# A change to a kernel

A Trainium2 kernel in raw Bass. Each change is traced through the code before it is run; then its result is given, and at the end why.

## The inputs

The reference program's inputs, by name, type and shape:

~~~text
x: float32 [12500, 256]
src: int32 [212500]
dst: int32 [212500]
L0_gnn_W: float32 [8, 256, 32]
L0_gnn_a_src: float32 [8, 32, 1]
L0_gnn_a_dst: float32 [8, 32, 1]
L0_ffn_Wr: float32 [256, 8]
L0_ffn_br: float32 [8]
L0_ffn_W1: float32 [8, 256, 256]
L0_ffn_b1: float32 [8, 256]
L0_ffn_g1: float32 [8, 256]
L0_ffn_be1: float32 [8, 256]
L0_ffn_m1: float32 [8, 256]
L0_ffn_v1: float32 [8, 256]
L0_ffn_W2: float32 [8, 256, 256]
L0_ffn_b2: float32 [8, 256]
L0_ffn_g2: float32 [8, 256]
L0_ffn_be2: float32 [8, 256]
L0_ffn_m2: float32 [8, 256]
L0_ffn_v2: float32 [8, 256]
L0_ffn_Wo: float32 [8, 256, 256]
L0_ffn_bo: float32 [8, 256]
L1_gnn_weight: float32 [512, 256]
L1_gnn_bias: float32 [256]
L1_ffn_gate_w: float32 [256, 8]
L1_ffn_gate_b: float32 [8]
L1_ffn_w1: float32 [8, 256, 1024]
L1_ffn_b1: float32 [8, 1024]
L1_ffn_w2: float32 [8, 1024, 256]
L1_ffn_b2: float32 [8, 256]
~~~

## The kernel

This version passes the check below. Parts that the changes do not touch are left out, as marked.

~~~python
import math
from contextlib import ExitStack
import concourse.bass as bass
from concourse import mybir
FP32 = mybir.dt.float32
BF16 = mybir.dt.bfloat16
F32R = mybir.dt.float32r
I32 = mybir.dt.int32
U32 = mybir.dt.uint32
ALU = mybir.AluOpType
ACT = mybir.ActivationFunctionType
AX = mybir.AxisListType
ADD, SUB, MUL, MAX, MIN = ALU.add, ALU.subtract, ALU.mult, ALU.max, ALU.min
REDUCE_MAX = bass.bass_isa.ReduceOp.max
P = 128
N = 12500
D = 256
KB = D // P
# ... lines 19 to 21 left out
NX = 8
LN_EPS, BN_EPS, ATT_EPS = 1e-5, 1e-3, 1e-10
LEAK = 0.2
NT = -(-N // P)
# ... lines 26 to 28 left out
NG = NT // GT
assert NG * GT == NT and NG % 2 == 0
ET = -(-E // P)
ETAIL = E - (ET - 1) * P
RB = -(-ET // P)
CH = 6
HT = CH // 2
CE = CH * P
RING = 4
MINC = 2
PADR = -(-(CE * (MINC + RING) + P) // P)
EROWS = RB * P + PADR
NOWHERE = 1 << 14
VT = 128
HUGE = 1e30
NA = D + H
NV = NA + 1
ND = 2 * H + 1
# ... lines 47 to 53 stand in the diff
FILL = -(-NX * SLOTS // (NT // GM * P))
XW = 2 * D + 2
# ... lines 56 to 62 stand in the diff
        def sem(ctx, name, pool_dma=False):
            if pool_dma:
                return top.enter_context(nc.semaphore(name))
            one = ctx.enter_context(nc.semaphore(name))
            of_phase.append(one)
            return one
        of_phase = []
        def phase(program, *args):
            with ExitStack() as ctx:
                program(nc, *args, ctx, sem, sbuf, psum)
                with nc.Block() as block:
                    @block.gpsimd
                    def _(gp):
                        for one in of_phase:
                            gp.sem_clear(one)
                of_phase.clear()
        def sbuf(ctx, name, shape, dt=FP32):
            return ctx.enter_context(nc.sbuf_tensor(name, shape, dt))
        def psum(ctx, name, shape=(P, 512), dt=FP32):
            return ctx.enter_context(nc.psum_tensor(name, list(shape), dt))
        k = {}
        k["void"] = scratch["void"]
        k["void_rows"] = iter(range(VOID))
        k["ident"] = sbuf(top, "ident", [P, P])
# ... lines 87 to 101 left out
def first_turn(eng, k, one, count=1):
    for _ in range(count):
        n = next(k["void_rows"])
        eng.dma_start(k["void"][n:n + 1, :], k["ident"][0:1, 0:16]).then_inc(one, 16)
def prepare(nc, a, k, scratch, ctx, sem, sbuf, psum):
# ... lines 107 to 125 left out
    row = sbuf(ctx, "visit_row", [1, 2 * P])
# ... lines 127 to 131 left out
    ps = psum(ctx, "ps_p")
    def s_(name):
        return sem(ctx, "p_" + name)
    padded, loaded, consts, floats, turned = map(s_, ("padded", "loaded", "consts", "floats", "turned"))
    reduced, written, spread, dve, tiles_ok = map(s_, ("reduced", "written", "spread", "dve", "tiles_ok"))
    listed, span_ok = map(s_, ("listed", "span_ok"))
    fetched = [sem(ctx, f"p_fetched{i}", pool_dma=True) for i in range(2)]
    full = RB * P * P
    with nc.Block() as block:
        @block.gpsimd
        def _(gp):
# ... lines 143 to 148 left out
            gp.memset(k["ident"][:, :], 0.0).then_inc(consts, 1)
# ... lines 150 to 158 left out
            for i in range(2):
                gp.indirect_dma_start(out=edge_i[:, i, :], out_offset=None,
                                      in_=scratch["dst_p"].rearrange("(r c) -> r c", c=P),
                                      in_offset=bass.IndirectOffsetOnAxis(ap=tiles_i[:, i:i + 1], axis=0)).then_inc(fetched[i], 16)
        @block.sync
        def _(sp):
            sp.wait_ge(padded, 4)
            r = ET - 1 - (RB - 1) * P
            for name in ("dst", "src"):
                e = a[name]
                sp.dma_start(raw[name][:, 0:RB - 1, :],
                             e[0:(RB - 1) * P * P].rearrange("(b r c) -> r b c", r=P, c=P)).then_inc(loaded, 16)
                sp.dma_start(raw[name][0:r, RB - 1, :],
                             e[(RB - 1) * P * P:(ET - 1) * P].rearrange("(r c) -> r c", c=P)).then_inc(loaded, 16)
                sp.dma_start(raw[name][r:r + 1, RB - 1, 0:ETAIL],
                             e[(ET - 1) * P:E].rearrange("(r c) -> r c", r=1)).then_inc(loaded, 16)
            sp.wait_ge(loaded, 96)
# ... lines 176 to 184 left out
            for i, to in enumerate((lows, highs)):
                sp.dma_start(to[:, :], ends_d[i:i + 1, :].to_broadcast([P, RB * P])).then_inc(spread, 16)
            sp.wait_ge(listed, 64)
        @block.vector
        def _(v):
            n = [0]
            def step(ins):
                n[0] += 1
                ins.then_inc(dve, 1)
                v.wait_ge(dve, n[0])
            v.wait_ge(loaded, 96)
            nc.vector.tensor_copy(dst_f[:, :, :], raw["dst"][:, :, :]).then_inc(floats, 1)
            v.wait_ge(floats, 1)
            nc.vector.tensor_reduce(ends[:, 0, :], dst_f[:, :, :], AX.X, MIN).then_inc(reduced, 1)
            nc.vector.tensor_reduce(ends[:, 1, :], dst_f[:, :, :], AX.X, MAX).then_inc(reduced, 1)
# ... lines 200 to 240 left out
        def _(pe):
            pe.wait_ge(consts, 8)
            pe.wait_ge(span_ok, 1)
            nc.tensor.transpose(ps[0:1, 0:P], span[:, 0:1], k["ident"][:, :])
            nc.tensor.transpose(ps[0:1, P:2 * P], span[:, 1:2], k["ident"][:, :]).then_inc(turned, 1)
def project_attention(nc, a, k, scratch, ctx, sem, sbuf, psum):
# ... lines 247 to 257 left out
    xT = [sbuf(ctx, f"xT1_{i}", [P, D]) for i in range(2)]
    gmax = [sbuf(ctx, f"gmax{i}", [P, H]) for i in range(2)]
    zb = sbuf(ctx, "shift_z", [P, NT, H])
    ps_t = [psum(ctx, f"ps1_t{i}") for i in range(2)]
    ps_h = [psum(ctx, f"ps1_h{i}") for i in range(2)]
    w_in = sem(ctx, "a_w_in")
# ... lines 264 to 274 left out
    xT_ok = sem(ctx, "a_xT")
    prod = sem(ctx, "a_prod")
    h_ok = sem(ctx, "a_h_ok")
# ... lines 278 to 282 left out
    passed = sem(ctx, "a_passed")
# ... lines 284 to 287 left out
        for par in range(2):
            body(NG - 2 + par, NG // 2 - 1, par, par == 1)
    def rows(dram, g, n=GT):
        return dram[bass.ds(g * (GT * P), n * P), :].rearrange("(t p) f -> p t f", p=P)
    with nc.Block() as block:
        @block.sync
        def _(sp):
# ... lines 295 to 299 left out
            def load(g, i, par, last):
                sp.wait_ge(x_free[par], i * 16 + 16)
                if not last:
                    sp.dma_start(xg[par][:, :, :], rows(a["x"], g)).then_inc(x_in[par], 16)
                else:
                    sp.dma_start(xg[par][:, 0:GT - 1, :], rows(a["x"], g, GT - 1)).then_inc(x_in[par], 16)
                    sp.wait_ge(x_in[par], 16 * (i + 1))
                    sp.dma_start(xg[par][0:TAIL, GT - 1, :], a["x"][(NT - 1) * P:N, :]).then_inc(x_in[par], 16)
            groups(sp, load)
        @block.vector
        def _(v):
# ... lines 311 to 348 left out
        def _(gp):
# ... lines 350 to 361 left out
        def _(pe):
# ... lines 363 to 388 left out
        def _(s):
# ... lines 390 to 415 left out
def hold(eng, passed):
    eng.sem_inc(passed, 1)
class Gather:
    def __init__(self, nc, k, scratch, table, width, tag, ctx, sem, sbuf):
        self.nc, self.k, self.scratch, self.table, self.tag = nc, k, scratch, table, tag
        self.rows = sbuf(ctx, f"{tag}_ring", [P, RING * CH, width])
# ... lines 422 to 425 left out
        self.ready = sem(ctx, f"{tag}_ready")
        self.free = sem(ctx, f"{tag}_free")
        self.passed = sem(ctx, f"{tag}_passed")
    def stage(self, sp):
        k, g_ = self.k, self
        def chunk(g, e0):
            sp.wait_ge(g_.free, g + 1)
            for to, name in ((g_.src, "src_p"), (g_.dst, "dst_p")):
                sp.dma_start(to[:, bass.ds(g % RING, 1), :].rearrange("p x c -> p (x c)"),
                             g_.scratch[name][bass.ds(e0, CE)].rearrange("(p c) -> p c", c=CH)).then_inc(g_.staged, 16)
            sp.wait_ge(g_.staged, g * 32 + 32)
        done = sp.alloc_register(f"{g_.tag}_sp_done")
        edge = sp.alloc_register(f"{g_.tag}_sp_edge")
        sp.reg_mov(done, 0)
        with sp.Fori(0, NT) as n:
            count = sp.value_load(k["visits"][0:1, bass.ds(n + VT, 1)], min_val=MINC, max_val=ET)
# ... lines 442 to 471 left out
def node_tiles(eng, k, name, start, first_chunk, chunk, end):
    done = eng.alloc_register(name)
    eng.reg_mov(done, 0)
    def tile(n, par, half):
        count = eng.value_load(k["visits"][0:1, bass.ds(n + VT, 1)], min_val=MINC, max_val=ET)
        start(n, par)
        first_chunk(0 if half is None else eng.snap(done, min_val=1, max_val=NT * ET), n, par, half)
# ... lines 479 to 487 left out
    end(eng.snap(done, min_val=1, max_val=NT * ET), 1)
def node_numbers(nc, k, v, node_no, nodes_ok, passed):
    for par in range(2):
        nc.vector.tensor_scalar(node_no[par][:, :], k["iota"][:, :], float((par - 2) * P), None, ADD).then_inc(nodes_ok, 1)
    def start(n, par):
        v.wait_ge(nodes_ok, n + 1)
        nc.vector.tensor_scalar(node_no[par][:, :], node_no[par][:, :], float(2 * P), None, ADD).then_inc(nodes_ok, 1)
        v.wait_ge(nodes_ok, n + 3)
        hold(v, passed)
# ... lines 497 to 504 left out
def nothing(*args):
    pass
class Split:
    def __init__(self, sbuf, ctx, name, shape):
        self.high = sbuf(ctx, name + "_high", shape, F32R)
        self.low = sbuf(ctx, name + "_low", shape, F32R)
    def lower(self, nc, full, *index):
        high, low = self.at(*index)
        return nc.vector.tensor_tensor(low, full, high.bitcast(FP32), SUB)
    def at(self, *index):
        index = (slice(None),) + index
        return self.high[index], self.low[index]
def products_of(nc, out, pairs):
    steps = [(x, y, i, j) for i, j in ((0, 1), (1, 0), (0, 0)) for x, y in pairs]
    for n, (x, y, i, j) in enumerate(steps):
        last = nc.tensor.matmul(out, x[i], y[j], start=n == 0, stop=n == len(steps) - 1)
    return last
def attention_edges(nc, k, scratch, ctx, sem, sbuf, psum):
# ... lines 523 to 526 left out
    ident = sbuf(ctx, "ea_ident", [P, P], BF16)
    w = sbuf(ctx, "ea_w", [P, CH, H])
    NR = ND + 1
    rows = sbuf(ctx, "ea_rows", [P, NT, NR])
# ... lines 531 to 540 left out
    ps_t = [psum(ctx, f"ea_t{i}") for i in range(2)]
# ... lines 542 to 544 left out
    nodes_ok, S1_ok, T_ok, ST_ok, S2_ok, E_ok, summed = map(s_, ("nodes", "S1_ok", "T_ok", "ST_ok", "S2_ok", "E_ok", "summed"))
# ... lines 546 to 552 left out
    with nc.Block() as block:
        @block.sync
        def _(sp):
            gat.stage(sp)
        @block.gpsimd
        def _(gp):
            gat.gather(gp)
        @block.vector
        def _(v):
# ... lines 562 to 564 left out
            nc.vector.tensor_copy(ident[:, :], k["ident"][:, :]).then_inc(ones_ok, 1)
# ... lines 566 to 616 left out
            def chunk(g, n, par):
                build(g, n, par)
                weigh(g)
                scores(g)
                release(g)
# ... lines 622 to 626 left out
        def _(pe):
# ... lines 628 to 630 left out
            def turn(g):
                for b in range(2):
                    pe.wait_ge(S1_ok, g * 2 + (b + 1))
                    hold(pe, gat.passed)
                    for j in range(HT):
                        last = nc.tensor.matmul(ps_t[b][:, j * P:(j + 1) * P],
                                                half_of(g, b)[:, j:j + 1, :].rearrange("p x n -> p (x n)"), ident[:, :],
                                                start=True, stop=True)
                    last.then_inc(T_ok, 1)
# ... lines 640 to 666 left out
            def chunk(g, n, par):
                turn(g)
                add_up(g, 0, par)
                hand_out(g, n)
                add_up(g, 1, par)
# ... lines 672 to 677 left out
        def _(s):
# ... lines 679 to 684 left out
            def chunk(g, n, par):
                for b in range(2):
                    s.wait_ge(T_ok, g * 2 + (b + 1))
                    nc.scalar.copy(ST[:, b * HT:(b + 1) * HT, :].rearrange("p t n -> p (t n)"), ps_t[b][:, 0:HT * P])\
                        .then_inc(ST_ok, 1)
                s.wait_ge(dl_ok, g + 1)
                nc.scalar.activation(w[:, :, :], lk[:, :, :], ACT.Exp).then_inc(w_ok, 1)
                for b in range(2):
                    s.wait_ge(summed, g * 2 + (b + 3))
                    hold(s, gat.passed)
                    nc.scalar.copy(S2[:, b * HT:(b + 1) * HT, :], half_of(g, b)).then_inc(S2_ok, 1)
                s.wait_ge(w_ok, g + 1)
                nc.scalar.copy(V[:, :, D:NA], w[:, :, :]).then_inc(wV_ok, 1)
# ... lines 698 to 713 left out
def mean_edges(nc, k, scratch, ctx, sem, sbuf, psum):
# ... lines 715 to 723 left out
    with nc.Block() as block:
        @block.sync
        def _(sp):
            gat.stage(sp)
        @block.gpsimd
        def _(gp):
            gat.gather(gp)
        @block.vector
        def _(v):
            start = node_numbers(nc, k, v, node_no, nodes_ok, gat.passed)
            def chunk(g, n, par):
                v.wait_ge(gat.staged, g * 32 + 32)
                for b in range(2):
                    v.wait_ge(summed, g * 2 + (b + 1))
                    incidence(nc, v, gat, S[:, b * HT:(b + 1) * HT, :], node_no, g, b, par).then_inc(S_ok, 1)
# ... lines 739 to 742 left out
        def _(pe):
# ... lines 744 to 748 left out
            def chunk(g, n, par):
                pe.wait_ge(gat.ready, g + 1)
                for b in range(2):
                    pe.wait_ge(S_ok, g * 2 + (b + 1))
                    for j in range(b * HT, (b + 1) * HT):
                        last = nc.tensor.matmul(ps_acc[par][:, 0:D], S[:, j, :],
                                                gat.slot(g, j).rearrange("p x f -> p (x f)"), start=False, stop=False)
                    last.then_inc(summed, 1)
                pe.wait_ge(summed, g * 2 + 4)
                pe.sem_inc(gat.free, 1)
# ... lines 759 to 785 left out
        self.n, self.half, self.par = n, half, par
    def next(self):
        return Group(self.n + 1, self.half + self.par, 1 - self.par)
    def prev(self):
        return Group(self.n - 1, self.half - 1 + self.par, 1 - self.par)
def mixture(nc, a, k, scratch, ctx, sem, sbuf, psum):
# ... lines 792 to 809 left out
    pair = range(2)
# ... lines 811 to 817 left out
    XT = [Split(sbuf, ctx, f"mXT{i}", [P, KB, T2]) for i in pair]
# ... lines 819 to 839 left out
    w_in, bn_in, bn_T, bn_copied, bn_eps, bn_pow, bn_sub, bn_ok = map(s_, (
# ... lines 841 to 845 left out
    T_ok, XT_ok, lg_ps, lg_ok, lm_ok, ls_in, le_ok, ls_ok, lr_ok, wg_ok = map(s_, (
        "T_ok", "XT_ok", "lg_ps", "lg_ok", "lm_ok", "ls_in", "le_ok", "ls_ok", "lr_ok", "wg_ok"))
    wT_ps, wT_ok, bo_ps, acc_ok = map(s_, ("wT_ps", "wT_ok", "bo_ps", "acc_ok"))
    p1_ok, h1_ok, p2_ok, h2_ok, y_ps, y_ok = map(s_, ("p1_ok", "h1_ok", "p2_ok", "h2_ok", "y_ps", "y_ok"))
    T2_ok, XT2_ok, pr_ps, pr_ok = map(s_, ("T2_ok", "XT2_ok", "pr_ps", "pr_ok"))
    x2_out = [s_(f"x2_out{i}") for i in pair]
    passed, filled, fill_ok = map(s_, ("passed", "filled", "fill_ok"))
    h1_high = s_("h1_high")
    W_stage = [s_(f"W_stage{i}") for i in pair]
    W_high, W_low, XT_low, XT2_low, h1_low, h2_low = map(s_, ("W_high", "W_low", "XT_low", "XT2_low", "h1_low", "h2_low"))
# ... lines 856 to 866 left out
    def stage_part(n):
        W, name, e = stages[n]
        return (slice(e, e + 2),) if name else ()
    def rows(dram, q):
        return dram[bass.ds(q.n * T2, T2), :].rearrange("(t p) f -> p t f", p=P)
    with nc.Block() as block:
        @block.sync
        def _(sp):
# ... lines 875 to 878 left out
            def load(q):
                sp.wait_ge(g_free, q.n + 1)
                sp.dma_start(U[q.par][:, :, :], rows(scratch["agg_a"], q)).then_inc(g_in[q.par], 16)
                sp.dma_start(R[q.par][:, :, :], rows(scratch["resid_a"], q)).then_inc(g_in[q.par], 16)
# ... lines 883 to 916 left out
        def _(gp):
# ... lines 918 to 944 left out
        def _(v):
# ... lines 946 to 970 left out
            def low(x, full, ready, at, done):
# ... lines 972 to 1107 left out
        def _(pe):
            pe.wait_ge(bn_in, 160)
            nc.tensor.transpose(psT[:, 0:5 * NB], bn_rows[0][:, :], k["ident"][0:5 * NB, 0:5 * NB]).then_inc(bn_T, 1)
            nc.tensor.transpose(psR[:, 0:5 * NB], bn_rows[1][:, :], k["ident"][0:5 * NB, 0:5 * NB]).then_inc(bn_T, 1)
# ... lines 1112 to 1114 left out
            def turn(q, x, count, done):
                pe.wait_ge(xl_ok, count * GM)
                for b in range(KB):
                    for j in range(GM):
                        last = nc.tensor.transpose(psT[:, b * T2 + j * P:b * T2 + (j + 1) * P], x[:, j, b * P:(b + 1) * P],
                                                   k["ident"][:, :])
                last.then_inc(done, 1)
# ... lines 1122 to 1131 left out
                    last = nc.tensor.transpose(psR[0:NX, j * P:(j + 1) * P], wg[q.par][:, j, :], k["ident"][:, :])
# ... lines 1133 to 1138 left out
            def layer1(q, e):
                pe.wait_ge(h1_ok, q.n * NX + (e + 1))
                for m in range(KB):
                    last = products_of(nc, ps1[e % 2][:, m * T2:(m + 1) * T2],
                                       [(W1.at(e, b, slice(m * P, (m + 1) * P)), XT[q.par].at(b)) for b in range(KB)])
                last.then_inc(p1_ok, 1)
            def layer2(q, e):
                pe.wait_ge(h1_ok, q.n * NX + (e + 1) + 2)
                pe.wait_ge(h2_ok, q.n * NX + (e + 1))
                pe.wait_ge(h1_low, q.n * NX + (e + 3))
                for m in range(KB):
                    last = products_of(nc, ps2[e % 2][:, m * T2:(m + 1) * T2],
                                       [(W2.at(e, b, slice(m * P, (m + 1) * P)), h1[e % 2].at(b)) for b in range(KB)])
                last.then_inc(p2_ok, 1)
# ... lines 1153 to 1204 left out
        def _(s):
# ... lines 1206 to 1215 left out
            def relu(ps, parts, layer, ready, done, lowered, q, e):
                s.wait_ge(ready, q.n * NX + (e + 1))
                s.wait_ge(lowered, q.n * NX + (e + 1))
                for m in range(KB):
                    c = e * KB + m
                    for part in parts:
                        last = nc.scalar.activation(part[:, m, :], ps[e % 2][:, m * T2:(m + 1) * T2], ACT.Relu,
                                                    bias=bn_b[layer][:, c:c + 1], scale=bn_s[layer][:, c:c + 1])
# ... lines 1224 to 1266 left out
def route(nc, a, k, scratch, out, ctx, sem, sbuf, psum):
    pair = range(2)
    Wg = sbuf(ctx, "rWg", [P, KB, NX])
    gb = sbuf(ctx, "rgb", [P, NX])
    bias = sbuf(ctx, "rbias", [P, D])
# ... lines 1272 to 1279 left out
    tok = [sbuf(ctx, f"tok{i}", [P, GT]) for i in pair]
# ... lines 1281 to 1291 left out
    xT = [sbuf(ctx, f"rxT{i}", [P, D]) for i in pair]
# ... lines 1293 to 1295 left out
    first = sbuf(ctx, "rfirst", [P, GT])
# ... lines 1297 to 1303 left out
    ps_t = [psum(ctx, f"r_ps_t{i}") for i in pair]
# ... lines 1305 to 1308 left out
    w_in, const, rdeg_ok, tok_ok = map(s_, ("w_in", "const", "rdeg_ok", "tok_ok"))
# ... lines 1310 to 1313 left out
    st_ok, mv_ok, ve_ok, rs_ok, xl_ok, T_ok, xT_ok, lg_ps = map(s_, (
        "st_ok", "mv_ok", "ve_ok", "rs_ok", "xl_ok", "T_ok", "xT_ok", "lg_ps"))
    dv, le_in, le_ok, oh_ok, cum_ps, slot_ok, pr_ok = map(s_, ("dv", "le_in", "le_ok", "oh_ok", "cum_ps", "slot_ok", "pr_ok"))
    tot_ps, tot_ok, passed = map(s_, ("tot_ps", "tot_ok", "passed"))
    def groups(eng, body):
        for par in range(2):
# ... lines 1320 to 1323 left out
        for par in range(2):
            body(NG - 2 + par, NG // 2 - 1, par, par == 1)
    def rows(dram, g, n=GT):
        return dram[bass.ds(g * (GT * P), n * P), :].rearrange("(t p) f -> p t f", p=P)
    with nc.Block() as block:
        @block.sync
        def _(sp):
# ... lines 1331 to 1333 left out
            def load(g, i, par, last):
                sp.wait_ge(g_free, g + 1)
                sp.dma_start(AG[par][:, :, :], rows(scratch["agg_b"], g)).then_inc(g_in[par], 16)
                sp.dma_start(TP[par][:, :, :], rows(scratch["top_b"], g)).then_inc(g_in[par], 16)
                sp.dma_start(X2[par][:, :, :], rows(scratch["x2"], g)).then_inc(g_in[par], 16)
            groups(sp, load)
        @block.gpsimd
        def _(gp):
# ... lines 1342 to 1351 left out
            def body(g, i, par, last):
# ... lines 1353 to 1366 left out
                for j in range(GT):
                    gp.indirect_dma_start(out=scratch["buf"], out_offset=bass.IndirectOffsetOnAxis(ap=slot_i[par][:, j:j + 1], axis=0),
                                          in_=XR[par][:, j, :], in_offset=None,
                                          bounds_check=NX * SLOTS - 1, oob_is_err=False).then_inc(sent[par], 16)
            gp.wait_ge(w_in, 48)
# ... lines 1372 to 1375 left out
        def _(v):
# ... lines 1377 to 1379 left out
            nc.vector.tensor_scalar(rdeg[:, :], k["deg"][:, :], 1.0, None, MAX).then_inc(rdeg_ok, 1)
            for par in pair:
                nc.vector.tensor_scalar(tok[par][:, :], tok_i[:, :], float((par - 2) * GT * P), None, ADD).then_inc(tok_ok, 1)
# ... lines 1383 to 1385 left out
            v.wait_ge(w_in, 48)
            v.wait_ge(tok_ok, 4)
            v.sem_inc(oh_ok, 1)
            def body(g, i, par, last):
                v.wait_ge(g_in[par], i * 48 + 48)
                for j in range(GT):
                    nc.vector.scalar_tensor_tensor(AG[par][:, j, :], AG[par][:, j, :], rdeg[:, bass.ds(g * GT + j, 1)],
                                                   TP[par][:, j, :], MUL, ADD).then_inc(o_ok, 1)
# ... lines 1394 to 1398 left out
                for j in range(GT):
                    nc.vector.scalar_tensor_tensor(XR[par][:, j, D:2 * D], AG[par][:, j, :], rn[par][:, j:j + 1],
                                                   X2[par][:, j, :], MUL, ADD).then_inc(x3_ok, 1)
                v.wait_ge(x3_ok, g * GT + GT)
                v.sem_inc(g_free, 1)
# ... lines 1404 to 1409 left out
                nc.vector.tensor_scalar(tok[par][:, :], tok[par][:, :], float(2 * GT * P), None, ADD).then_inc(pr_ok, 1)
                v.wait_ge(rs_ok, g + 1)
                for j in range(GT):
                    nc.vector.tensor_scalar(XR[par][:, j, 0:D], XR[par][:, j, D:2 * D], mv[par][:, j, 0:1],
                                            rs[par][:, j:j + 1], SUB, MUL).then_inc(xl_ok, 1)
# ... lines 1415 to 1420 left out
                def step(ins):
                    n[0] += 1
                    ins.then_inc(dv, 1)
                    v.wait_ge(dv, g * STEPS + n[0])
# ... lines 1425 to 1428 left out
                nc.vector.tensor_tensor(lg[:, :, :], lg[:, :, :], wide(lm[:, :]), SUB).then_inc(le_in, 1)
# ... lines 1430 to 1433 left out
                step(nc.vector.tensor_reduce(lm[:, :], lg[:, :, :], AX.X, MAX))
                step(nc.vector.tensor_tensor(eq[:, :, :], lg[:, :, :], wide(lm[:, :]), ALU.is_equal))
                step(nc.vector.tensor_tensor(eq[:, :, :], eq[:, :, :], less(), MUL))
                step(nc.vector.tensor_reduce(first[:, :], eq[:, :, :], AX.X, MIN))
                step(nc.vector.tensor_tensor(oh[:, :, :], less(), wide(first[:, :]), ALU.is_equal))
# ... lines 1439 to 1443 left out
                nc.vector.tensor_copy(XR[par][:, :, 2 * D + 1], tok[par][:, :]).then_inc(tok_ok, 1)
                v.wait_ge(cum_ps, g + 1)
                step(nc.vector.tensor_tensor(eq[:, :, :], ps_c[:, 0:GT * NX].rearrange("p (t e) -> p t e", t=GT),
                                             oh[:, :, :], MUL))
                nc.vector.tensor_copy(before_[:, 0, :], before_[:, GT, :]).then_inc(oh_ok, 1)
                step(nc.vector.tensor_reduce(pos[:, :], eq[:, :, :], AX.X, ADD))
                step(nc.vector.tensor_scalar(over[:, :], pos[:, :], float(CAP), float(FAR), ALU.is_ge, MUL))
                step(nc.vector.scalar_tensor_tensor(pos[:, :], pos[:, :], float(NX * SLOTS), over[:, :], ADD, ADD))
                v.wait_ge(tok_ok, g + 5)
                nc.vector.scalar_tensor_tensor(slot_i[par][:, :], first[:, :], float(SLOTS), pos[:, :], MUL, ADD)\
# ... lines 1454 to 1456 left out
            nc.vector.tensor_scalar(cf[:, :], ps_l[0:1, 0:NX], float(CAP), 1.0 / TC, MIN, MUL).then_inc(tot_ok, 1)
            v.wait_ge(tot_ok, 1)
            nc.vector.tensor_scalar(cf[:, :], cf[:, :], 0.5 - 0.5 / TC, None, ADD).then_inc(tot_ok, 1)
            v.wait_ge(tot_ok, 2)
            nc.vector.tensor_scalar(k["chunks"][:, :], cf[:, :], 1.0, None, MAX).then_inc(tot_ok, 1)
        @block.tensor
        def _(pe):
            pe.wait_ge(w_in, 48)
            pe.wait_ge(tok_ok, 4)
            def body(g, i, par, last):
                for j in range(GT + 1):
                    if j < GT:
                        pe.wait_ge(xl_ok, g * GT + (j + 1))
                        if j >= 2:
                            pe.wait_ge(xT_ok, g * GT + (j - 1))
                        for b in range(KB):
                            last_i = nc.tensor.transpose(ps_t[j % 2][:, b * P:(b + 1) * P],
                                                         XR[par][:, j, b * P:(b + 1) * P], k["ident"][:, :])
                        last_i.then_inc(T_ok, 1)
                    if j:
                        pe.wait_ge(xT_ok, g * GT + j)
                        for b in range(KB):
                            last_i = nc.tensor.matmul(ps_l[:, (j - 1) * NX:j * NX], xT[(j - 1) % 2][:, b * P:(b + 1) * P],
# ... lines 1480 to 1490 left out
        def _(s):
            s.sem_inc(ss_ok, 1)
            for par in pair:
                first_turn(s, k, x_out[par])
            def body(g, i, par, last):
                for j in range(GT):
                    s.wait_ge(o_ok, g * GT + (j + 1))
                    s.wait_ge(ss_ok, g * GT + (j + 1))
                    nc.scalar.activation(sq[:, :], AG[par][:, j, :], ACT.Square, accum_out=ss[par][:, j:j + 1])\
                        .then_inc(ss_ok, 1)
                s.wait_ge(x3_ok, g * GT + GT)
                if not last:
                    s.dma_start(rows(out, g), XR[par][:, :, D:2 * D]).then_inc(x_out[par], 16)
                else:
                    s.dma_start(rows(out, g, GT - 1), XR[par][:, 0:GT - 1, D:2 * D]).then_inc(x_out[par], 16)
                    s.dma_start(out[(NT - 1) * P:N, :], XR[par][0:TAIL, GT - 1, D:2 * D]).then_inc(x_out[par], 16)
                for j in range(GT):
                    s.wait_ge(T_ok, g * GT + (j + 1))
                    nc.scalar.copy(xT[j % 2][:, :], ps_t[j % 2][:, 0:D]).then_inc(xT_ok, 1)
                s.wait_ge(le_in, g + 1)
                nc.scalar.activation(lg[:, :, :], lg[:, :, :], ACT.Exp).then_inc(le_ok, 1)
            groups(s, body)
            s.wait_ge(x_out[0], 16 * (NG // 2 + 1))
# ... lines 1514 to 1529 stand in the diff
    odd = sbuf(ctx, "xodd", [P, CT, D], I32)
# ... lines 1531 to 1586 stand in the diff
                    gp.indirect_dma_start(out=out, out_offset=bass.IndirectOffsetOnAxis(ap=tok[:, j:j + 1], axis=0),
                                          in_=YR[:, j, :], in_offset=None,
# ... lines 1589 to 1692 stand in the diff
        "L1_gnn_weight", "L1_gnn_bias", "L1_ffn_gate_w", "L1_ffn_gate_b",
        "L1_ffn_w1", "L1_ffn_b1", "L1_ffn_w2", "L1_ffn_b2"]
_SCRATCH = {"tab_a": (NP, NA), "resid_a": (NP, D), "agg_a": (NP, NV), "x2": (NP, D), "top_b": (NP, D),
            "tab_b": (NP, D), "agg_b": (NP, D), "buf": (NT // GM * FILL * P, XW),
            "void": (VOID, 16)}
_INT_SCRATCH = {"src_p": (EROWS * P,), "dst_p": (EROWS * P,)}
def kernel(**inputs):
    import numpy as _np
    import concourse.bacc as _bacc
    from concourse.bass_utils import run_bass_kernel_spmd as _run
    nc = _bacc.Bacc("TRN2", target_bir_lowering=False, num_devices=1)
    arrays, args = {}, {}
    for name in _INS:
        x = _np.ascontiguousarray(inputs[name])
        arrays[f"in_{name}_dram"] = x
        args[name] = nc.dram_tensor(f"in_{name}_dram", x.shape, mybir.dt.from_np(x.dtype), kind="ExternalInput").ap()
    scratch = {n: nc.dram_tensor(n, s, FP32, kind="Internal").ap() for n, s in _SCRATCH.items()}
    scratch.update({n: nc.dram_tensor(n, s, I32, kind="Internal").ap() for n, s in _INT_SCRATCH.items()})
# ... lines 1711 to 1714 left out
~~~

## The check

Each version is built for the chip and then run in the instruction-level simulator with its race detector on. The run must end, and the outputs must be finite and agree with the reference within bounds. A version can fail by a data race, a semaphore race, a deadlock, NaN or inf, wrong values, a read of memory that it has not written, or a refusal by the build. The simulator fills memory that was never written with NaN and refuses most reads of bytes that still belong to an earlier tile. The race detector takes semaphore waits and drains, with what follows from them, as order. Queue order serves between TensorE's matmuls and transposes, except in the row-tile case below; on another engine it does not order a compute instruction's write after an earlier compute instruction's read, whatever the distance. It also counts as data races, when nothing orders them, two engines on one PSUM bank and 32-partition quadrant, reads included; two matmuls from different row tiles of one tiling mode into one bank and quadrant; and two Pool instructions in which different Q7 cores both read or both write the same 16 partitions, the cores being counted from each operand's start partition. A wait on an engine's compute instruction covers its earlier compute instructions. Most reads of SBUF or PSUM bytes last written under another tensor's name are refused, padding included.

## Change 1, to the kernel above

~~~diff
--- before.py
+++ after.py
@@ -47,7 +47,7 @@
 FH = 1024
 FB = FH // P
 CAP = max(1, math.ceil(1.25 * N / NX))
-TC = 512
+TC = 256
 CT = TC // P
 SLOTS = -(-CAP // TC) * TC
 GM = 2
@@ -56,7 +56,7 @@
 FAR = 1 << 16
 BIGGEST = 3.4028234663852886e38
 NN_INF = 1e4
-VOID = 16
+VOID = 24
 def build(nc, a, out, scratch):
     top = ExitStack()
     with top:
@@ -1514,16 +1514,22 @@
             s.wait_ge(x_out[1], 16 * (NG // 2 + 2))
 def experts(nc, a, k, scratch, out, ctx, sem, sbuf, psum):
     pair = range(2)
-    w1 = [sbuf(ctx, f"xw1{i}", [P, KB, FH]) for i in pair]
-    w2 = [sbuf(ctx, f"xw2{i}", [P, FB, D]) for i in pair]
-    b2 = [sbuf(ctx, f"xb2{i}", [P, D]) for i in pair]
+    WF = KB * FH + FB * D
+    PIECES = 8
+    WP = WF // PIECES
+    RH = 4
+    AHEAD = 2
+    stage = [sbuf(ctx, f"xw_stage{i}", [P, WF]) for i in pair]
+    W = [Split(sbuf, ctx, f"xw{i}", [P, WF]) for i in pair]
+    b2 = sbuf(ctx, "xb2", [P, NX, D])
     b1r = sbuf(ctx, "xb1r", [NX * FB, P])
     b1T = sbuf(ctx, "xb1T", [P, NX * FB])
     b1 = [sbuf(ctx, f"xb1{i}", [P, FB]) for i in pair]
     XN = sbuf(ctx, "xXN", [P, CT, D])
-    XB = sbuf(ctx, "xXB", [P, CT, XW - D])
-    xT = sbuf(ctx, "xxT", [P, KB, TC])
-    hid = sbuf(ctx, "xhid", [P, FB, TC])
+    XB = sbuf(ctx, "xXB", [P, 2, CT, XW - D])
+    XT = Split(sbuf, ctx, "xxT", [P, KB, TC])
+    hid = Split(sbuf, ctx, "xhid", [P, RH, TC])
+    hid_full = sbuf(ctx, "xhid_full", [P, RH, TC])
     Y = sbuf(ctx, "xY", [P, CT, D])
     C = sbuf(ctx, "xC", [P, CT, D])
     Z = sbuf(ctx, "xZ", [P, CT, D])
@@ -1531,56 +1537,74 @@
     num = sbuf(ctx, "xnum", [P, CT, D])
     YR = sbuf(ctx, "xYR", [P, CT, D])
     tok = sbuf(ctx, "xtok", [P, CT], I32)
-    ps_t = [psum(ctx, f"x_ps_t{i}") for i in pair]
-    ps_h = [psum(ctx, f"x_ps_h{i}") for i in pair]
-    ps_y = [psum(ctx, f"x_ps_y{i}") for i in pair]
+    ps_t = psum(ctx, "x_ps_t")
+    ps_h = [psum(ctx, f"x_ps_h{i}") for i in range(RH)]
+    ps_y = [psum(ctx, f"x_ps_y{i}") for i in range(CT)]
     def s_(name):
         return sem(ctx, "x_" + name)
-    b_in, b_T, b_ok, bc_ok = map(s_, ("b_in", "b_T", "b_ok", "bc_ok"))
+    b_in, b_T, b_ok, bc_ok, b2_in, blank = map(s_, ("b_in", "b_T", "b_ok", "bc_ok", "b2_in", "blank"))
     w_in = [s_(f"w_in{i}") for i in pair]
-    n_in, n_free, r_in, r_free = map(s_, ("n_in", "n_free", "r_in", "r_free"))
-    T_ok, xT_ok, h_ps, h_ok, y_ps, y_ok = map(s_, ("T_ok", "xT_ok", "h_ps", "h_ok", "y_ps", "y_ok"))
+    W_high, W_low, n_in, r_in, r_free = map(s_, ("W_high", "W_low", "n_in", "r_in", "r_free"))
+    T_ok, xT_high, xT_low = map(s_, ("T_ok", "xT_high", "xT_low"))
+    h_ps, h_ok, h_low, l2_ok, y_ps, y_ok = map(s_, ("h_ps", "h_ok", "h_low", "l2_ok", "y_ps", "y_ok"))
     dv, row_ok, row_free, passed = map(s_, ("dv", "row_ok", "row_free", "passed"))
     sent = sem(ctx, "x_sent", pool_dma=True)
     STEPS = 8
+    MOST = NX * SLOTS // TC + 1
+    def w1_at(par, part, b, m):
+        return W[par].at()[part][:, b * FH + m * P:b * FH + (m + 1) * P]
+    def w2_at(par, part, m):
+        return W[par].at()[part][:, KB * FH + m * D:KB * FH + (m + 1) * D]
+    def piece(x, n):
+        return x[:, n * WP:(n + 1) * WP]
     def all_experts(eng, name, before, chunk, after):
         done = eng.alloc_register(name)
         eng.reg_mov(done, 0)
         row = eng.alloc_register(name + "_row")
-        def one(e, i, par, last):
+        def here():
+            return eng.snap(done, min_val=0, max_val=MOST), eng.snap(row, min_val=0, max_val=(MOST - 2) * TC)
+        def step():
+            eng.reg_add(done, done, 1)
+            eng.reg_add(row, row, TC)
+        def one(e, i, par, left):
             count = eng.value_load(k["chunks"][0:1, bass.ds(e, 1)], min_val=1, max_val=SLOTS // TC)
-            g = eng.snap(done, min_val=0, max_val=NX * SLOTS // TC)
-            before(e, i, par, g)
             eng.reg_mov(row, e * SLOTS)
-            with eng.Fori(0, count):
-                g = eng.snap(done, min_val=0, max_val=NX * SLOTS // TC)
-                chunk(g, eng.snap(row, min_val=0, max_val=(NX * SLOTS // TC - 1) * TC), par)
-                eng.reg_add(done, done, 1)
-                eng.reg_add(row, row, TC)
-            if not last:
-                after(e, i, par, eng.snap(done, min_val=0, max_val=NX * SLOTS // TC))
-        with eng.Fori(0, NX // 2 - 1) as i:
+            before(e, i, par, eng.snap(done, min_val=0, max_val=MOST))
+            chunk(*here(), e, par, left > 0)
+            step()
+            with eng.Fori(1, count):
+                chunk(*here(), e, par, False)
+                step()
+            after(e, i, par, left)
+        with eng.Fori(0, NX // 2 - 2) as i:
             for par in range(2):
-                one(i * 2 + par, i, par, False)
-        for par in range(2):
-            one(NX - 2 + par, NX // 2 - 1, par, True)
+                one(i * 2 + par, i, par, 9)
+        for n in range(4):
+            one(NX - 4 + n, NX // 2 - 2 + n // 2, n % 2, 3 - n)
         return done
     def nothing(*args):
         pass
     with nc.Block() as block:
         @block.sync
         def _(sp):
-            def chunk(g, row, par):
-                rows = scratch["buf"][bass.ds(row, TC), :].rearrange("(t p) f -> p t f", p=P)
-                sp.wait_ge(n_free, g + 1)
-                sp.dma_start(XN[:, :, :], rows[:, :, 0:D]).then_inc(n_in, 16)
+            sp.dma_start(b1r[:, :], a["L1_ffn_b1"].rearrange("e (m p) -> (e m) p", p=P)).then_inc(b_in, 16)
+            sp.dma_start(b2[:, :, :], a["L1_ffn_b2"].rearrange("(x e) d -> x e d", x=1).to_broadcast([P, NX, D])).then_inc(b2_in, 16)
+            first_turn(sp, k, r_in)
+            def rows(row):
+                return scratch["buf"][bass.ds(row, TC), :].rearrange("(t p) f -> p t f", p=P)
+            def chunk(g, row, e, par, first):
+                sp.wait_ge(T_ok, g + 1)
+                sp.dma_start(XN[:, :, :], rows(row)[:, :, 0:D]).then_inc(n_in, 16)
                 sp.wait_ge(r_free, g + 1)
-                sp.dma_start(XB[:, :, :], rows[:, :, D:XW]).then_inc(r_in, 16)
-            all_experts(sp, "x_sp", nothing, chunk, nothing)
+                sp.dma_start(XB[:, bass.ds(g % 2, 1), :, :].rearrange("p x t f -> p (x t) f"), rows(row)[:, :, D:XW]).then_inc(r_in, 16)
+            done = all_experts(sp, "x_sp", nothing, chunk, nothing)
+            g = sp.snap(done, min_val=1, max_val=MOST)
+            sp.wait_ge(T_ok, g + 1)
+            sp.dma_start(XN[:, :, :], rows(0)[:, :, 0:D]).then_inc(n_in, 16)
         @block.gpsimd
         def _(gp):
             gp.sem_inc(row_free, 1)
-            def chunk(g, row, par):
+            def chunk(g, row, e, par, first):
                 gp.wait_ge(row_ok, g + 1)
                 hold(gp, passed)
                 for j in range(CT):
@@ -1589,104 +1613,180 @@
                                           bounds_check=N - 1, oob_is_err=False).then_inc(sent, 16)
                 gp.wait_ge(sent, g * (16 * CT) + 16 * CT)
                 gp.sem_inc(row_free, 1)
-            all_experts(gp, "x_pool", nothing, chunk, nothing)
+            done = all_experts(gp, "x_pool", nothing, chunk, nothing)
+            chunk(gp.snap(done, min_val=1, max_val=MOST), None, None, None, False)
         @block.vector
         def _(v):
+            v.sem_inc(y_ok, 1)
+            nc.vector.memset(Y[:, :, :], 0.0).then_inc(blank, 1)
+            nc.vector.memset(XB[:, 1, :, :], float(FAR)).then_inc(blank, 1)
+            v.wait_ge(b_T, 1)
+            nc.vector.tensor_copy(b1T[:, :], ps_t[:, 0:NX * FB]).then_inc(b_ok, 1)
+            v.wait_ge(blank, 2)
             v.sem_inc(r_free, 1)
-            v.sem_inc(y_ok, 2)
-            v.wait_ge(b_T, 1)
-            nc.vector.tensor_copy(b1T[:, :], ps_t[0][:, 0:NX * FB]).then_inc(b_ok, 1)
-            def before(e, i, par, g):
-                v.wait_ge(w_in[par], i * 48 + 48)
-                hold(v, passed)
-            def chunk(g, row, par):
+            def lower(par, n, ready):
+                v.wait_ge(W_high, ready)
+                high, low = W[par].at()
+                nc.vector.tensor_tensor(piece(low, n), piece(stage[par], n), piece(high, n).bitcast(FP32), SUB).then_inc(W_low, 1)
+            def turned_low(at):
+                v.wait_ge(xT_high, at)
+                nc.vector.tensor_tensor(XT.low[:, :, :], ps_t[:, :].rearrange("p (b t) -> p b t", b=KB),
+                                        XT.high[:, :, :].bitcast(FP32), SUB).then_inc(xT_low, 1)
+            def finish(g):
                 n = [0]
                 def step(ins):
                     n[0] += 1
                     ins.then_inc(dv, 1)
                     v.wait_ge(dv, g * STEPS + n[0])
+                def xb(lo, hi):
+                    return XB[:, bass.ds((g + 1) % 2, 1), :, lo:hi].rearrange("p x t f -> p (x t) f")
                 v.wait_ge(r_in, g * 16 + 16)
-                for j in range(CT):
-                    v.wait_ge(y_ps, g * CT + (j + 1))
-                    nc.vector.tensor_tensor(Y[:, j, :], ps_y[j % 2][:, 0:D], b2[par][:, :], ADD).then_inc(y_ok, 1)
-                v.wait_ge(y_ok, g * CT + CT + 2)
-                step(nc.vector.tensor_tensor(Y[:, :, :], Y[:, :, :], XB[:, :, D:D + 1].to_broadcast([P, CT, D]), MUL))
-                step(nc.vector.tensor_scalar(C[:, :, :], Y[:, :, :], -BIGGEST, BIGGEST, MAX, MIN))
-                step(nc.vector.tensor_tensor(odd[:, :, :], C[:, :, :], Y[:, :, :], ALU.not_equal))
-                step(nc.vector.tensor_tensor(num[:, :, :], Y[:, :, :], Y[:, :, :], ALU.is_equal))
-                step(nc.vector.tensor_scalar(Z[:, :, :], C[:, :, :], -NN_INF, NN_INF, MAX, MIN))
-                step(nc.vector.tensor_tensor(Z[:, :, :], Z[:, :, :], num[:, :, :], MUL))
+                yield step(nc.vector.tensor_tensor(Y[:, :, :], Y[:, :, :], xb(D, D + 1).to_broadcast([P, CT, D]), MUL))
+                yield step(nc.vector.tensor_scalar(C[:, :, :], Y[:, :, :], -BIGGEST, BIGGEST, MAX, MIN))
+                yield step(nc.vector.tensor_tensor(odd[:, :, :], C[:, :, :], Y[:, :, :], ALU.not_equal))
+                yield step(nc.vector.tensor_tensor(num[:, :, :], Y[:, :, :], Y[:, :, :], ALU.is_equal))
+                yield step(nc.vector.tensor_scalar(Z[:, :, :], C[:, :, :], -NN_INF, NN_INF, MAX, MIN))
+                yield step(nc.vector.tensor_tensor(Z[:, :, :], Z[:, :, :], num[:, :, :], MUL))
                 hold(v, passed)
-                step(nc.vector.copy_predicated(C[:, :, :], odd[:, :, :], Z[:, :, :]))
+                yield step(nc.vector.copy_predicated(C[:, :, :], odd[:, :, :], Z[:, :, :]))
                 v.wait_ge(row_free, g + 1)
-                step(nc.vector.tensor_copy(tok[:, :], XB[:, :, D + 1]))
-                nc.vector.tensor_tensor(YR[:, :, :], C[:, :, :], XB[:, :, 0:D], ADD).then_inc(row_ok, 1)
+                step(nc.vector.tensor_copy(tok[:, :], xb(D + 1, D + 2).rearrange("p t f -> p (t f)")))
+                nc.vector.tensor_tensor(YR[:, :, :], C[:, :, :], xb(0, D), ADD).then_inc(row_ok, 1)
                 v.wait_ge(row_ok, g + 1)
                 v.sem_inc(r_free, 1)
-            all_experts(v, "x_dve", before, chunk, nothing)
+                yield
+            for n in range(PIECES):
+                lower(0, n, n + 1)
+            turned_low(1)
+            v.wait_ge(b2_in, 16)
+            def chunk(g, row, e, par, first):
+                last = finish(g)
+                for m in range(FB):
+                    v.wait_ge(h_ok, g * FB + (m + 2))
+                    hold(v, passed)
+                    nc.vector.tensor_tensor(hid.low[:, m % RH, :], hid_full[:, m % RH, :],
+                                            hid.high[:, m % RH, :].bitcast(FP32), SUB).then_inc(h_low, 1)
+                    if first:
+                        lower(1 - par, m, (e + 1) * PIECES + (m + 1))
+                    next(last)
+                turned_low(g + 2)
+                v.wait_ge(y_ps, g + 2)
+                hold(v, passed)
+                for j in range(CT):
+                    ins = nc.vector.tensor_tensor(Y[:, j, :], ps_y[j][:, 0:D], b2[:, bass.ds(e, 1), :].rearrange("p x d -> p (x d)"), ADD)
+                ins.then_inc(y_ok, 1)
+                v.wait_ge(y_ok, g + 2)
+            done = all_experts(v, "x_dve", nothing, chunk, nothing)
+            for _ in finish(v.snap(done, min_val=1, max_val=MOST)):
+                pass
         @block.tensor
         def _(pe):
-            pe.sem_inc(n_free, 1)
+            pe.sem_inc(T_ok, 1)
+            pe.sem_inc(y_ps, 1)
+            pe.sem_inc(l2_ok, RH)
             pe.wait_ge(b_in, 16)
-            nc.tensor.transpose(ps_t[0][:, 0:NX * FB], b1r[:, :], k["ident"][0:NX * FB, 0:NX * FB]).then_inc(b_T, 1)
+            nc.tensor.transpose(ps_t[:, 0:NX * FB], b1r[:, :], k["ident"][0:NX * FB, 0:NX * FB]).then_inc(b_T, 1)
             pe.wait_ge(b_ok, 1)
-            def before(e, i, par, g):
-                pe.wait_ge(w_in[par], i * 48 + 48)
-                hold(pe, passed)
-            def chunk(g, row, par):
-                pe.wait_ge(n_in, g * 16 + 16)
+            def turn(loaded):
+                pe.wait_ge(n_in, loaded)
                 for b in range(KB):
                     for j in range(CT):
-                        last = nc.tensor.transpose(ps_t[b][:, j * P:(j + 1) * P], XN[:, j, b * P:(b + 1) * P], k["ident"][:, :])
-                    last.then_inc(T_ok, 1)
-                pe.wait_ge(T_ok, g * KB + KB)
-                pe.sem_inc(n_free, 1)
-                pe.wait_ge(xT_ok, g * KB + KB)
-                for m in range(FB):
-                    pe.wait_ge(h_ok, g * FB + (m + 1))
-                    for b in range(KB):
-                        last = nc.tensor.matmul(ps_h[m % 2][:, :], w1[par][:, b, m * P:(m + 1) * P], xT[:, b, :],
-                                                start=b == 0, stop=b == KB - 1)
-                    last.then_inc(h_ps, 1)
-                pe.wait_ge(h_ok, g * FB + FB + 2)
+                        last = nc.tensor.transpose(ps_t[:, b * TC + j * P:b * TC + (j + 1) * P], XN[:, j, b * P:(b + 1) * P],
+                                                   k["ident"][:, :])
+                last.then_inc(T_ok, 1)
+            def before(e, i, par, g):
+                pe.wait_ge(W_low, e * PIECES + PIECES)
+                hold(pe, passed)
+            def layer1(par, m):
+                steps = [(x, y, b) for b in range(KB) for x, y in ((0, 1), (1, 0), (0, 0))]
+                for n, (x, y, b) in enumerate(steps):
+                    last = nc.tensor.matmul(ps_h[m % RH][:, 0:TC], w1_at(par, x, b, m), XT.at(b)[y],
+                                            start=n == 0, stop=n == len(steps) - 1)
+                last.then_inc(h_ps, 1)
+            def layer2(g, par, m):
+                pe.wait_ge(h_low, g * FB + (m + 1))
+                if m == 0:
+                    pe.wait_ge(y_ok, g + 1)
+                hold(pe, passed)
                 for j in range(CT):
-                    pe.wait_ge(y_ok, g * CT + (j + 1))
-                    for b in range(FB):
-                        last = nc.tensor.matmul(ps_y[j % 2][:, 0:D], hid[:, b, j * P:(j + 1) * P], w2[par][:, b, :],
-                                                start=b == 0, stop=b == FB - 1)
-                    last.then_inc(y_ps, 1)
+                    for n, (x, y) in enumerate(((0, 1), (1, 0), (0, 0))):
+                        last = nc.tensor.matmul(ps_y[j][:, 0:D], hid.at(m % RH, slice(j * P, (j + 1) * P))[x], w2_at(par, y, m),
+                                                start=m == 0 and n == 0, stop=m == FB - 1 and n == 2)
+                last.then_inc(l2_ok, 1)
+            def chunk(g, row, e, par, first):
+                pe.wait_ge(xT_low, g + 1)
+                hold(pe, passed)
+                for m in range(FB + AHEAD):
+                    if m < FB:
+                        layer1(par, m)
+                    if m == FB - 1:
+                        turn(g * 16 + 32)
+                    if m >= AHEAD:
+                        layer2(g, par, m - AHEAD)
+                pe.wait_ge(l2_ok, g * FB + FB + RH)
+                pe.sem_inc(y_ps, 1)
+            turn(16)
             all_experts(pe, "x_pe", before, chunk, nothing)
         @block.scalar
         def _(s):
-            s.sem_inc(h_ok, 2)
-            s.dma_start(b1r[:, :], a["L1_ffn_b1"].rearrange("e (m p) -> (e m) p", p=P)).then_inc(b_in, 16)
             def load(e, par):
-                s.dma_start(w1[par][:, :, :], a["L1_ffn_w1"][bass.ds(e, 1), :, :].rearrange("x (k p) f -> p (x k) f", p=P))\
-                    .then_inc(w_in[par], 16)
-                s.dma_start(w2[par][:, :, :], a["L1_ffn_w2"][bass.ds(e, 1), :, :].rearrange("x (m p) f -> p (x m) f", p=P))\
-                    .then_inc(w_in[par], 16)
-                s.dma_start(b2[par][:, :], a["L1_ffn_b2"][bass.ds(e, 1), :].to_broadcast([P, D])).then_inc(w_in[par], 16)
+                w1 = stage[par][:, 0:KB * FH].rearrange("p (k f) -> p k f", k=KB)
+                w2 = stage[par][:, KB * FH:WF].rearrange("p (m f) -> p m f", m=FB)
+                s.dma_start(w1, a["L1_ffn_w1"][bass.ds(e, 1), :, :].rearrange("x (k p) f -> p (x k) f", p=P)).then_inc(w_in[par], 16)
+                s.dma_start(w2, a["L1_ffn_w2"][bass.ds(e, 1), :, :].rearrange("x (m p) f -> p (x m) f", p=P)).then_inc(w_in[par], 16)
+            def raise_(par, n):
+                nc.scalar.copy(piece(W[par].high, n), piece(stage[par], n)).then_inc(W_high, 1)
+            def turned_high(at):
+                s.wait_ge(T_ok, at)
+                nc.scalar.copy(XT.high[:, :, :].rearrange("p b t -> p (b t)"), ps_t[:, :]).then_inc(xT_high, 1)
             load(0, 0)
             load(1, 1)
+            s.wait_ge(w_in[0], 32)
+            for n in range(PIECES):
+                raise_(0, n)
+            s.wait_ge(W_low, PIECES)
+            load(2, 0)
             s.wait_ge(b_ok, 1)
+            turned_high(2)
             def before(e, i, par, g):
-                s.wait_ge(h_ok, g * FB + 2)
+                s.wait_ge(h_ok, g * FB + 1)
                 hold(s, passed)
                 nc.scalar.copy(b1[par][:, :], b1T[:, bass.ds(e * FB, FB)]).then_inc(bc_ok, 1)
                 s.wait_ge(bc_ok, e + 1)
-            def chunk(g, row, par):
-                for b in range(KB):
-                    s.wait_ge(T_ok, g * KB + (b + 1))
-                    nc.scalar.copy(xT[:, b, :], ps_t[b][:, :]).then_inc(xT_ok, 1)
+                if par == 0:
+                    s.wait_ge(w_in[1], i * 32 + 32)
+                else:
+                    s.wait_ge(w_in[0], i * 32 + 64)
+                s.wait_ge(y_ps, g + 1)
+                hold(s, passed)
+            def before_last(e, i, par, g):
+                s.wait_ge(h_ok, g * FB + 1)
+                hold(s, passed)
+                nc.scalar.copy(b1[par][:, :], b1T[:, bass.ds(e * FB, FB)]).then_inc(bc_ok, 1)
+                s.wait_ge(bc_ok, e + 1)
+            def start(e, i, par, g):
+                if isinstance(e, int) and e == NX - 1:
+                    before_last(e, i, par, g)
+                else:
+                    before(e, i, par, g)
+            def chunk(g, row, e, par, first):
                 for m in range(FB):
                     s.wait_ge(h_ps, g * FB + (m + 1))
-                    nc.scalar.activation(hid[:, m, :], ps_h[m % 2][:, :], ACT.Relu, bias=b1[par][:, m:m + 1])\
-                        .then_inc(h_ok, 1)
-            def after(e, i, par, g):
-                s.wait_ge(y_ok, g * CT + 2)
-                hold(s, passed)
-                load(e + 2, par)
-            all_experts(s, "x_act", before, chunk, after)
+                    s.wait_ge(l2_ok, g * FB + (m + 1))
+                    hold(s, passed)
+                    for part in (hid.high, hid_full):
+                        ins = nc.scalar.activation(part[:, m % RH, :], ps_h[m % RH][:, 0:TC], ACT.Relu, bias=b1[par][:, m:m + 1])
+                    ins.then_inc(h_ok, 1)
+                    if first:
+                        raise_(1 - par, m)
+                turned_high(g + 3)
+            def after(e, i, par, left):
+                if left > 2:
+                    s.wait_ge(W_low, e * PIECES + 2 * PIECES)
+                    hold(s, passed)
+                    load(e + 3, 1 - par)
+            s.sem_inc(h_ok, 1)
+            all_experts(s, "x_act", start, chunk, after)
 _INS = ["x", "src", "dst", "L0_gnn_W", "L0_gnn_a_src", "L0_gnn_a_dst",
         "L0_ffn_Wr", "L0_ffn_br", "L0_ffn_W1", "L0_ffn_b1", "L0_ffn_g1", "L0_ffn_be1", "L0_ffn_m1", "L0_ffn_v1",
         "L0_ffn_W2", "L0_ffn_b2", "L0_ffn_g2", "L0_ffn_be2", "L0_ffn_m2", "L0_ffn_v2", "L0_ffn_Wo", "L0_ffn_bo",
~~~

### Trace

1. Hunks in order.
   - `TC` goes from 512 to 256, so `CT` is 2. `SLOTS`, the limits on `chunks`, and the row arithmetic follow.
   - `VOID` grows to 24.
   - `experts` buffers: `stage`, `W` as F32R `Split`s, `b2` for all experts, `XB` with two halves, `XT`, `hid` with four slots, `hid_full`.
   - PSUM: one `ps_t`, four `ps_h`, two `ps_y`. New semaphores: `W_high`, `W_low`, `xT_high`, `xT_low`, `h_low`, `l2_ok`, `b2_in`, `blank`.
   - `all_experts` peels the first chunk of each expert and the last four experts.
   - SP takes `b1r`, `b2`, a `first_turn` on `r_in`, and one extra `XN` load. Pool runs one extra chunk.
   - Vector delays `finish` by one chunk. PE interleaves `layer1`, `turn` and `layer2`. Scalar stages weights and raises them to F32R.

2. Sizes. `CAP` is 1954 and `SLOTS` is 8·256 = 2048, as before. The `chunks` formula gives 256/256 + 0.498 = 1.498 for 256 tokens and 1.502 for 257, so rounding to nearest makes it a ceiling; 1954 gives 8.13, hence 8. `MOST` is 65 and the highest row is 14336 + 7·256 = 16128 = `(MOST - 2) * TC`. The row register reaches 16384 only after the last `here()`. These agree.

3. Space. `WF` is 4096 words, 16 KiB. `stage` takes 32 KiB, `W` 64, `b2` 8, the `XT` pair 4, the `hid` pair 8, `hid_full` 4, `XN` 2, `XB` about 4, and six `[P, CT, D]` tensors 12. That is near 139 KiB plus the top tensors, well short of 208. PSUM takes 7 banks of 8. `ps_t` holds `KB * TC` = 512 fp32, exactly one bank.

4. `XN` and `ps_t`. PE raises `T_ok` to 1; SP loads chunk 0; `turn(16)` makes it 2; the turn in chunk g makes it g+3. SP chunk g waits g+1, so `XN` is free. With G chunks, the extra load waits G+1, which the turn in chunk G-2 gives; the last turn waits `(G-1)*16+32` = 16(G+1), the extra load included. Each `n_in` load is issued only after the turn that consumed its predecessor, so one load is in flight. Could the turn overwrite `ps_t` under a reader? PE passed `xT_low >= g+1`, and `turned_low` itself waited on `xT_high`, so both readers have finished, in turn.

5. `XT`. `turned_high(g + 3)` waits on a turn issued after every `layer1` of chunk g; the Trainium skill says matmuls complete in program order, so the old `XT` has been consumed. `turned_low(g + 2)` follows it through `xT_high`. Closed.

6. `ps_h` has no explicit free wait, so is `layer1(4)` early? The preceding pass ran `layer2` for m=1, waiting `h_low >= g*8+2`. The vector instruction behind that waited `h_ok >= g*8+3`, and activation m brings `h_ok` to g*8+m+2, so activations 0 and 1 are complete. Slot 0 is free. At m=7 the same holds for slot 3, and at a chunk boundary `layer2(7)` covers everything.

7. `hid`. Activation m waits `l2_ok >= g*8+m+1`. The initial 4 plus `layer2(m-4)` reaches that number exactly. That `layer2` waited for `h_low` of the same m, so `hid_full` is free as well. PE's final wait, g*8+12, equals 4+8(g+1). `ps_y` is guarded by `y_ok >= g+1` and `y_ps >= g+2`, both starting at 1.

8. Weights. The scalar `start` waits `y_ps >= g+1`, so PE has left `W[1-par]`. For e=5 the wait `w_in[0] >= 128` covers loads 0, 2, 4, 6; for e=6, `w_in[1] >= 128` covers 1, 3, 5, 7. `load(e + 3, 1 - par)` follows `W_low >= e*8+16`, so that stage has been read. e=4 has left 3 and loads 7; later experts load nothing. Each `w_in` semaphore has one expert in flight, and nothing waits on half of it.

9. `finish`. It yields seven times after steps and once at the end, matching the eight `next(last)` calls; `dv` gets 8 increments, equal to `STEPS`. At g=0, `Y` is zeroed and `XB[:, 1]` is `FAR`, both behind `blank >= 2`; `tok` is then out of bounds and Pool skips the rows. Pool's extra chunk pairs with the final `finish(G)`.

10. `XB` and `r_in`. SP issues `first_turn(sp, k, r_in)`, which brings 16. In chunk g it does `sp.wait_ge(r_free, g + 1)` and a load into half g%2 with `.then_inc(r_in, 16)`. Vector's `finish(g)` does `v.wait_ge(r_in, g * 16 + 16)` and later `v.sem_inc(r_free, 1)`. `r_free` starts at 1. The buffer halves are right: chunk 1 writes half 1 after `finish(0)` has read it. Is more than one load in flight on `r_in`?

11. By hand. `r_free` is 1 before `finish(0)` runs, so load 0 may be issued while the void copy is unfinished; `finish(0)` waits 16, and either DMA can supply it. Then `finish(0)` makes `r_free` 2 having waited for 16 only, not for load 0, and SP issues load 1. Now `finish(1)` waits 32, meaning void copy plus load 0, while load 1 also increments `r_in`. In general load g needs `finish(g-1)`, which waited g·16, covering loads up to g-2; loads g-1 and g can be together in flight.

12. Does another path order load g-1 before load g? SP never waits on `r_in`, and its `T_ok` wait concerns `XN`. Both loads are issued from SP, but the Trainium skill's DMA page says completion is not FIFO per issuing engine, and that with two DMAs in flight on one semaphore a wait can pass before the earlier data has landed; it asks for one semaphore per in-flight slot. Other double-buffered loads here use `g_in[par]` or `x_in[par]`, and the attention load even waits on `x_in[par]` before a second increment. `XB` has two slots and a single `r_in`, and with the void copy and load 0 both in flight on it the wait of `finish(0)` is ambiguous.

13. Tail. `finish(G)` waits 16G+16, the whole sum, so clearing `r_in` at the phase end is safe. `b_in`, `b2_in` and `blank` are waited for at their full counts.

14. Forecast: counts, slots, PSUM and weights close. The fault is `r_in`, shared by the void copy and load 0, with a partial wait in `finish(0)`. It exists structurally from the first chunk. A semaphore race is expected to be reported first. The remaining doubt is whether same-queue DMA increments are judged as ordered.

Verdict before the run: it fails with a semaphore race (chance of passing: 24 in 100).

### Result

The version failed with a semaphore race.

~~~text
SemaphoreRace: DVE (I-16991) waits for semaphore $167 x_r_in >= 16, which can be met by SP (I-10730) (incremented it to 16) and also by SP (I-10782) (incremented it to 32): on hardware the wait may pass after either.
~~~

## Trying a fix

Steps 10 to 12 found it. DVE's `x_r_in >= 16` is the wait of `finish(0)`; SP's two increments, to 16 and 32, are the void copy and load 0. Completion of each predecessor before the next `XB` load would cure it; one SP wait supplies that for every chunk.

~~~diff
--- before.py
+++ after.py
@@ -1597,4 +1597,5 @@
                 sp.dma_start(XN[:, :, :], rows(row)[:, :, 0:D]).then_inc(n_in, 16)
                 sp.wait_ge(r_free, g + 1)
+                sp.wait_ge(r_in, g * 16 + 16)
                 sp.dma_start(XB[:, bass.ds(g % 2, 1), :, :].rearrange("p x t f -> p (x t) f"), rows(row)[:, :, D:XW]).then_inc(r_in, 16)
             done = all_experts(sp, "x_sp", nothing, chunk, nothing)
~~~

Before load g, SP now sees 16g+16: the void copy and loads 0 to g-1. Load g's increment is thus ordered after everything `finish(g)` counts, and `finish(G)` still meets 16G+16. The new wait needs only DMAs already issued, so it adds no deadlock, and no buffer or semaphore is added. The remaining risk is a second fault in the rewritten PE, Scalar and Vector pipeline that the early stop hid; the trace's counts there close, so passing is likely. Chance of passing: 82 in 100.

The patched version passed the check.

The pass confirms that load g can no longer supply a count that `finish(g)` awaits; the patched version was not run on a chip. The patch cures the fault. It gives up the overlap of load g-1, or at first of the void copy, with load g, and SP's next `XN` load also queues behind the added wait. Two `r_in` semaphores, one for each half of `XB`, could be used instead; no run tested that.

## Why change 1 failed

The rule that decides the case comes from the message and from the Trainium skill's DMA page: two DMAs in flight on one semaphore can let a wait pass before the earlier data has landed.

In the kernel before the change, Vector's chunk g waited for load g itself before `v.sem_inc(r_free, 1)`, so only one `XB` load was in flight. In the changed kernel `finish(G)` waits for the whole sum.

The trace in hindsight. The forecast was right. Steps 10 to 12 decided it: step 11 counts `r_in` by hand and finds that the void copy and load 0 can each supply the 16 that `finish(0)` awaits. The doubt left in step 14, whether same-queue DMA increments are judged as ordered, is settled for the two in the message: they are not. The pass of the patched version, with one added SP wait, agrees with the closed counts in steps 4 to 9. Steps 10 to 12 rest on printed lines; the rounding in step 2 and the top tensors in step 3 are not shown by the printed lines.

To carry over. When a change delays a consumer by one chunk and doubles its buffer, check whether two DMAs, a priming one included, can now be in flight on one semaphore, and whether each new increment is ordered after the consumer's wait or after the increments that this wait counts. An issuer that waits for the earlier total before adding to it gives the second.
